# A change to a kernel

A Trainium2 kernel in raw Bass for eight cores. Each change is traced through the code before it is run; then its result is given, and at the end why.

## The inputs

From the reference program:

~~~python
kernel_name = 'mk_seq_postln_d2_jaxref_r8_5086c0'
~~~

The reference program's inputs, by name, type and shape, before any split over the cores:

~~~text
L0_attn_x: float32 [16, 256, 128]
L0_attn_log_A: float32 [128, 32]
L0_attn_B_w: float32 [32, 128]
L0_attn_B_b: float32 [32]
L0_attn_C_w: float32 [32, 128]
L0_attn_C_b: float32 [32]
L0_attn_D_skip: float32 [128]
L0_attn_dt_w: float32 [128, 128]
L0_attn_dt_b: float32 [128]
L0_ffn_w_freq_real: float32 [128, 128]
L0_ffn_w_freq_imag: float32 [128, 128]
L0_ffn_bias: float32 [128]
L1_attn_xk: float32 [4, 128, 128]
L1_attn_xv: float32 [4, 128, 128]
L1_attn_time_decay: float32 [128, 1]
L1_attn_time_first: float32 [128, 1]
L1_attn_time_mix_k: float32 [1, 1, 128]
L1_attn_time_mix_v: float32 [1, 1, 128]
L1_attn_time_mix_r: float32 [1, 1, 128]
L1_attn_Wk: float32 [128, 128]
L1_attn_Wv: float32 [128, 128]
L1_attn_Wr: float32 [128, 128]
L1_attn_Wo: float32 [128, 128]
L1_ffn_w_gate: float32 [352, 128]
L1_ffn_w_up: float32 [352, 128]
L1_ffn_w_down: float32 [128, 352]
~~~

## The kernel

This version passes the check below. Parts that the changes do not touch are left out, as marked.

~~~python
from contextlib import ExitStack
import numpy as np
import concourse.bass as bass
# ... lines 4 to 10 stand in the diff
CORES = 8
P = 128
BATCH, SEQ = 16, 256
NSEQ = BATCH // CORES
T = NSEQ * SEQ
NT = T // P
TPS = SEQ // P
NST = 32
DL = P // NST
NG = P // DL
QD = P // 32
FF = 352
FCH = [(0, 128), (128, 128), (256, 96)]
NFT = len(FCH)
QB = 16
WGU = 2 * NFT * P
# ... lines 27 to 40 stand in the diff
F_ID4 = F_DT + P
F_S0 = F_ID4 + 32
F_BC = F_S0 + QD * DL
F_X = F_BC + 2 * NST
F_RED = F_X + T
F_ID = F_RED + 60
F_END = F_ID + P
F_SECOND = F_X + SEQ
(W_FR, W_FI, W_COS, W_SIN, W_NSIN, W_K, W_V, W_R, W_O, W_CEN, W_G) = range(11)
NW = W_CEN + 1
# ... lines 51 to 55 left out
NI = len(ITEMS)
N0 = NI // NSEQ
BATCHES = [[i, i + 1] for i in range(0, NI, 2)]
BATCH_OF = [b for b, items in enumerate(BATCHES) for _ in items]
B0 = BATCH_OF[N0 - 1] + 1
# ... lines 61 to 68 left out
PREP_BANK = 7
UNITS = [(0, 0, TPS)] + [(1, t, 1) for t in range(TPS)]
NU = len(UNITS)
TILES_TO = [s * TPS + t0 + n for s, t0, n in UNITS]
UNIT_OF = [u for u, (_, _, n) in enumerate(UNITS) for _ in range(n)]
A_BANK, B_BANK = (7, 0, 2), (4, 1, 3)
V_BANK, V_COL = (Y_BANK[0], A_BANK[1], A_BANK[2]), (0, SEQ, SEQ)
G_BANK, UP_BANK = (7, 4, 0, 2), (5, 6, 1, 3)
def build(nc, first_in, mats, wq_in, out):
    with ExitStack() as ctx:
        def sb(name, shape, dt=F32):
            return ctx.enter_context(nc.sbuf_tensor(name, shape, dt))
        def sem(name):
            return ctx.enter_context(nc.semaphore(name))
        def sems(name, n=NU):
            return [sem(f"{name}{i}") for i in range(n)]
# ... lines 85 to 89 left out
        mat = sb("mat", [P, NW + 1, P])
        wq = sb("wq", [P, WQN])
# ... lines 92 to 96 left out
        nhalf = sb("nhalf", [P, TPS])
# ... lines 98 to 102 left out
        pq = sb("pq", [P, 2, P])
        mfftT = sb("mfftT", [P, P])
        mfftC = sb("mfftC", [P, P])
        cb_rep = sb("cb_rep", [P, P])
        woc = sb("woc", [P, P])
        wmix = sb("wmix", [P, 6, P])
        wgT = sb("wgT", [P, FF])
# ... lines 110 to 116 stand in the diff
        neg = sb("neg", [P, T])
        pos = sb("pos", [P, T])
        dtt = sb("dtt", [P, T])
        uu = sb("uu", [P, T])
        rest = sb("rest", [P, 2, T])
        part = sb("part", [P, 2, 3, T], BF16)
        du3 = sb("du3", [P, 2, QD, T], BF16)
# ... lines 124 to 131 left out
        squared = sb("squared", [P, 4, NSEQ, TPS, P])
        ss = both("ss", [P, 3, TPS])
        ve = both("ve", [P, 3, TPS])
        rstd = both("rstd", [P, 3, TPS])
        zc = both("zc", [P, TPS, P])
        x2 = both("x2", [P, TPS, P])
# ... lines 138 to 154 left out
        xam = both("xam", [P, SEQ // QB])
        xsc = both("xsc", [P, SEQ // QB])
        xri = both("xri", [P, SEQ // QB])
# ... lines 158 to 160 left out
        hg = tiles("hg", [P, FF])
        hv = tiles("hv", [P, FF])
        hn = tiles("hn", [P, FF])
        hgrid = tiles("hgrid", [P, FF], BF16)
        ham = tiles("ham", [P, FF // QB])
        hsc = tiles("hsc", [P, FF // QB])
        hri = tiles("hri", [P, FF // QB])
        hqT = tiles("hqT", [P, len(FCH) * P])
        ss4 = tiles("ss4", [P, 1])
        ve4 = tiles("ve4", [P, 1])
        rs4 = tiles("rs4", [P, 1])
        yo = tiles("yo", [P, P])
        bank = [ctx.enter_context(nc.psum_tensor(f"bank{i}", [P, T], F32)) for i in range(8)]
        s_first = sem("x0_vecs_dt_bc_loaded"); s_second = sem("x1_reduction_identity_loaded"); s_wq = sem("ffn_weights_loaded"); s_late = sem("late_mats_loaded")
        s_out = sem("out_stored")
# ... lines 176 to 181 stand in the diff
        hi_dt = sem("dt_parts_scalar"); hi_u = sem("u_parts_scalar")
        lo_dt = sem("dt_remainders"); lo_u = sem("u_remainders")
        moved = sem("parts_moved")
        dt_sp = sem("dt_spread"); u_sp = sem("u_spread"); decay_ok = sem("decay"); drive_ok = sem("drive")
        state_ok = sem("state"); read_g = sem("read_gpsimd"); read_v = sem("read_vector")
        red_ok = sem("batch_reduced")
        y_sb = sem("y_out"); l1_mm = sem("centred_product")
        sq1 = sem("norm1_squares"); rs1 = sem("norm1_rstd"); zc_ok = sem("fourier_rows")
        sq2 = sem("norm2_squares"); rs2 = sem("norm2_rstd"); x2_ok = sem("x2_rows")
        x2_tr = sem("x2_transposed"); x2T_ok = sem("x2_transposed_out")
        k_mm = sem("key_product"); v_mm = sem("value_product"); r_mm = sem("gate_product")
        k_min = sem("key_clamped"); kc_ok = sem("key_exp"); kce_ok = sem("key_first")
        kv_ok = sem("key_value"); kve_ok = sem("key_value_first"); sk_ok = sem("key_scan")
        skv_ok = sem("key_value_scan"); wk_ok = sem("denominator"); wkv_ok = sem("numerator")
        rec_ok = sem("denominator_inverse"); th_ok = sem("gate_tanh"); o1_ok = sem("gated_numerator")
        oT_ok = sem("time_mix"); z3_mm = sem("time_mix_rows")
        sq3 = sem("norm3_squares"); rs3 = sem("norm3_rstd"); x3_ok = sem("x3_rows")
        xq_v = sems("x_quant_vector"); xg_ok = sems("x_grid"); hgrid_ok = sems("h_grid", NT); xq_tr = sem("x_quant_transposed"); xqT_ok = sem("x_quant_out")
# ... lines 200 to 203 left out
        def blocks(a):
            return a.rearrange("p (b e) -> p b e", e=QB)
        def spread(s):
            return s.unsqueeze(2).to_broadcast([P, s.shape[1], QB])
# ... lines 208 to 211 left out
        def cols(u):
            _, t0, n = UNITS[u]
            return slice(t0 * P, (t0 + n) * P)
        def tiles_of(u):
            _, t0, n = UNITS[u]
            return range(t0, t0 + n)
        def seq_cols(s):
            return slice(s * SEQ, (s + 1) * SEQ)
# ... lines 220 to 224 left out
        def h_on_grid(t):
            return bank[UP_BANK[t]][:, 0:FF]
# ... lines 227 to 229 left out
        prepared = {}
        @block.sync
        def _(sp):
            sp.dma_start(first[:, 0:F_SECOND], first_in[:, 0:F_SECOND]).then_inc(s_first, 16)
            sp.dma_start(first[:, F_SECOND:], first_in[:, F_SECOND:]).then_inc(s_second, 16)
            sp.dma_start(wq[:, :], wq_in).then_inc(s_wq, 16)
            sp.dma_start(mat[:, W_FR:NW, :], mats[:, W_FR:NW, :]).then_inc(s_late, 16)
            for s in range(NSEQ):
                for j, (dt_done, u_done, n) in enumerate(((hi_dt, hi_u, 1), (hi_dt, hi_u, 2), (lo_dt, lo_u, 2))):
# ... lines 239 to 241 left out
                        sp.dma_start(du3[32 * j:32 * j + 32, :, q, seq_cols(s)],
                                     part[32 * q:32 * q + 32, :, j, seq_cols(s)]).then_inc(moved, 16)
            for t in range(NT):
                sp.wait_ge(yo_ok[t], 1)
                sp.dma_start(out[t * P:(t + 1) * P, :], yo[t][:, :]).then_inc(s_out, 16)
            sp.wait_ge(s_out, 16 * NT)
# ... lines 248 to 253 stand in the diff
                nc.gpsimd.memset(sk[s][:, 0:1], 0.0).then_inc(g_prep, 1)
                nc.gpsimd.memset(skv[s][:, 0:1], 0.0).then_inc(g_prep, 1)
            for a in av:
                nc.gpsimd.memset(seqs(a[:, :])[:, :, 0:1], 0.0).then_inc(g_prep, 1)
            pool.wait_ge(s_first, 16)
            nc.gpsimd.tensor_copy(bc_rep[:, :, :, :], w_bc.rearrange("p (a n) -> p a n", a=2).unsqueeze(2)
# ... lines 260 to 262 left out
            def lowest(s):
                c = seq_cols(s)
                for k, (hi, lo) in enumerate(((hi_dt, lo_dt), (hi_u, lo_u))):
                    pool.wait_ge(hi, 2 * s + 2)
                    pool.wait_ge(lo, 2 * s + 1)
                    nc.gpsimd.tensor_tensor(part[:, k, 2, c], rest[:, k, c], part[:, k, 1, c], ALU.subtract).then_inc(lo, 1)
            lowest(0)
            pool.wait_ge(c_ok, 1)
            def second_rest():
                c = seq_cols(1)
                for k, (whole, hi, lo) in enumerate(((dtt, hi_dt, lo_dt), (uu, hi_u, lo_u))):
                    pool.wait_ge(hi, 3)
                    nc.gpsimd.tensor_tensor(rest[:, k, c], whole[:, c], part[:, k, 0, c], ALU.subtract).then_inc(lo, 1)
            def second_dt_u():
# ... lines 277 to 279 left out
                nc.gpsimd.tensor_tensor(dtt[:, c], pos[:, c], neg[:, c], ALU.add).then_inc(dt_ok, 1)
                pool.wait_ge(dt_ok, 2)
                pool.wait_ge(s_second, 16)
                nc.gpsimd.tensor_tensor(uu[:, c], dtt[:, c], xt[:, c], ALU.mult).then_inc(u_ok, 1)
            def read(i):
                if i == N0:
# ... lines 286 to 289 left out
                nc.gpsimd.tensor_tensor(seqs(pp[i % NH][:, :]), seqs(hh[i % NH][:, :]), slots(crep, i),
                                        ALU.mult).then_inc(read_g, 1)
            def rsqrt(i, u, squares, done):
                s, t0, n = UNITS[u]
                w = slice(t0, t0 + n)
                pool.wait_ge(squares, TILES_TO[u])
                nc.gpsimd.tensor_scalar(ve[s][:, i, w], ss[s][:, i, w], 1.0 / P, LN_EPS, ALU.mult, ALU.add).then_inc(done, 1)
                pool.wait_ge(done, 2 * u + 1)
                nc.gpsimd.tensor_tensor(rstd[s][:, i, w], ve[s][:, i, w], nhalf[:, w], ALU.pow).then_inc(done, 1)
            def numerator(u):
# ... lines 300 to 302 left out
                nc.gpsimd.tensor_tensor(wkv[s][:, c], kve[s][:, c], skv[s][:, c], ALU.add).then_inc(wkv_ok, 1)
            def gated(u):
# ... lines 305 to 307 left out
                nc.gpsimd.tensor_tensor(o1[s][:, c], th[s][:, c], wkv[s][:, c], ALU.mult).then_inc(o1_ok, 1)
            def normalise_h(t):
                pool.wait_ge(h_v[t], 4)
                nc.gpsimd.tensor_tensor(blocks(hn[t][:, :]), blocks(hv[t][:, :]), spread(hri[t][:, :]),
                                        ALU.mult).then_inc(h_q[t], 1)
            def requantise_h(t):
# ... lines 314 to 324 stand in the diff
                nc.gpsimd.tensor_scalar(ve4[t][:, :], ss4[t][:, :], 1.0 / P, LN_EPS, ALU.mult, ALU.add).then_inc(rs4_ok[t], 1)
                pool.wait_ge(rs4_ok[t], 1)
                nc.gpsimd.tensor_tensor(rs4[t][:, :], ve4[t][:, :], nhalf[:, 0:1], ALU.pow).then_inc(rs4_ok[t], 1)
            for i in range(NI):
                if i not in VEC_READS:
                    read(i)
                if i == 3:
                    second_dt_u()
                if i == 5:
# ... lines 334 to 342 stand in the diff
                    rsqrt(1, 0, sq2, rs2)
            numerator(0)
            gated(0)
            rsqrt(0, 1, sq1, rs1)
            rsqrt(0, 2, sq1, rs1)
# ... lines 348 to 361 stand in the diff
            normalise_h(2)
            requantise_h(1)
            requantise_h(2)
            for t in range(NT):
                rsqrt4(t)
        @block.scalar
        def _(act):
            def step(ins, name):
                prepared[name] = len(prepared) + 1
                ins.then_inc(a_prep, 1)
# ... lines 372 to 374 left out
            def softplus(s):
                c = seq_cols(s)
                z = bank[PREP_BANK if s else Z_BANK][:, 0:SEQ]
                act.wait_ge(z_mm, s + 1)
                nc.scalar.activation(neg[:, c], z, ACT.Abs, bias=vec[:, V_DTB:V_DTB + 1]).then_inc(sp_abs, 1)
                act.wait_ge(sp_abs, 3 * s + 1)
                nc.scalar.activation(neg[:, c], neg[:, c], ACT.Exp, scale=-1.0).then_inc(sp_abs, 1)
                act.wait_ge(sp_abs, 3 * s + 2)
                nc.scalar.activation(neg[:, c], neg[:, c], ACT.Ln, bias=1.0).then_inc(sp_abs, 1)
            softplus(0)
            act.wait_ge(a_prep, prepared['minus A'])
            step(nc.scalar.activation(asc[:, :], asc[:, :], ACT.Copy, scale=-1.0), 'A')
            def decay(i):
# ... lines 388 to 391 left out
                for k, g in enumerate(ITEMS[i][0]):
                    ins = nc.scalar.activation(a[:, k, 1:SEQ], dt[:, k, 1:SEQ], ACT.Exp, scale=asc[:, g:g + 1])
                ins.then_inc(decay_ok, 1)
            def split_high(s):
                c = seq_cols(s)
                act.wait_ge(dt_ok, s + 1)
                nc.scalar.activation(part[:, 0, 0, c], dtt[:, c], ACT.Copy).then_inc(hi_dt, 1)
                act.wait_ge(u_ok, s + 1)
                nc.scalar.activation(part[:, 1, 0, c], uu[:, c], ACT.Copy).then_inc(hi_u, 1)
            def split_middle(s):
                c = seq_cols(s)
                act.wait_ge(lo_dt, 2 * s + 1)
                nc.scalar.activation(part[:, 0, 1, c], rest[:, 0, c], ACT.Copy).then_inc(hi_dt, 1)
                act.wait_ge(lo_u, 2 * s + 1)
                nc.scalar.activation(part[:, 1, 1, c], rest[:, 1, c], ACT.Copy).then_inc(hi_u, 1)
            def first_c():
                act.wait_ge(c_mm, 1)
                nc.scalar.activation(crep[:, seq_cols(0)], bank[C_BC][:, 0:SEQ], ACT.Identity,
                                     bias=vec[:, V_CB:V_CB + 1]).then_inc(c_ok, 1)
            def second_b_c():
                c = seq_cols(1)
                act.wait_ge(c_mm, 2)
                nc.scalar.activation(brep[:, c], bank[PREP_BANK][:, 0:SEQ], ACT.Identity,
                                     bias=vec[:, V_BB:V_BB + 1]).then_inc(b_ok, 1)
                nc.scalar.activation(crep[:, c], bank[PREP_BANK][:, SEQ:T], ACT.Identity,
                                     bias=vec[:, V_CB:V_CB + 1]).then_inc(c_ok, 1)
            def prep(g):
                if g == 1:
                    step(nc.scalar.activation(cst[:, C_D1:C_D1 + 1], vec[:, V_D:V_D + 1], ACT.Identity, bias=1.0), 'd plus 1')
                    act.wait_ge(s_second, 16)
                    act.wait_ge(a_prep, prepared['d plus 1'])
                    step(nc.scalar.activation(diag[:, :], ident, ACT.Copy, scale=cst[:, C_D1:C_D1 + 1]), 'diag')
                if g == 2:
                    step(nc.scalar.activation(cst[:, C_LAM0:C_LAM0 + 1], vec[:, V_DECAY:V_DECAY + 1], ACT.Exp), 'decay')
                    step(nc.scalar.activation(cst[:, C_FIRST:C_FIRST + 1], vec[:, V_FIRST:V_FIRST + 1], ACT.Exp), 'first')
                    step(nc.scalar.activation(cst[:, C_1MK:C_1MR + 1], vec[:, V_MK:V_MR + 1], ACT.Identity, scale=-1.0, bias=1.0), '1 - mix')
# ... lines 428 to 431 left out
                if g == 8:
                    act.wait_ge(a_prep, prepared['decay'])
                    step(nc.scalar.activation(cst[:, C_LAM:C_LAM + 1], cst[:, C_LAM0:C_LAM0 + 1], ACT.Exp, scale=-1.0), 'lam')
                    act.wait_ge(a_prep, prepared['lam'])
                    step(nc.scalar.activation(lam_row[:, :], zeros[:, :], ACT.Identity, bias=cst[:, C_LAM:C_LAM + 1]), 'lam row')
                    step(nc.scalar.activation(cst[:, C_EPS:C_EPS + 1], zeros[:, 0:1], ACT.Copy, bias=K_EPS), 'eps')
                    step(nc.scalar.activation(biasb[:, :], zeros[:, 0:P], ACT.Identity, bias=vec[:, V_BIAS:V_BIAS + 1]), 'bias')
                if g == 11:
                    act.wait_ge(p_prep, 1)
                    step(nc.scalar.activation(pq[:, :, :], bank[PREP_BANK][:, 0:2 * P].rearrange("p (a b) -> p a b", b=P),
                                              ACT.Copy, scale=1.0 / P), 'pq')
                if g == 13:
                    act.wait_ge(p_prep, 2)
                    step(nc.scalar.activation(mfftT[:, :], bank[PREP_BANK][:, 0:P], ACT.Copy), 'mfftT')
                if g == 15:
                    act.wait_ge(p_prep, 3)
                    step(nc.scalar.activation(mfftC[:, :], bank[PREP_BANK][:, 0:P], ACT.Copy), 'mfftC')
                if g == 17:
                    act.wait_ge(p_prep, 4)
                    step(nc.scalar.activation(mat[:, W_G, :], bank[PREP_BANK][:, 0:P], ACT.Copy), 'G')
                    step(nc.scalar.activation(cb_rep[:, :], bank[PREP_BANK][:, P:2 * P], ACT.Copy), 'cb')
                    step(nc.scalar.activation(woc[:, :], bank[PREP_BANK][:, 2 * P:3 * P], ACT.Copy, scale=0.5), 'woc')
                if 9 <= g < 12:
                    i = g - 9
                    if i == 0:
                        act.wait_ge(s_late, 16)
                    step(nc.scalar.activation(wmix[:, 2 * i, :], mat[:, W_K + i, :], ACT.Copy,
# ... lines 459 to 473 stand in the diff
                nc.scalar.activation(yT[s][:, c], bank[Y_BANK[s]][:, c], ACT.Copy).then_inc(y_sb, 1)
            def squares(i, u, src, done):
                s = UNITS[u][0]
                for k, t in enumerate(tiles_of(u)):
                    nc.scalar.activation(squared[:, i, s, t, :], src(k, t), ACT.Square,
                                         accum_out=ss[s][:, i, t:t + 1]).then_inc(done, 1)
            def squares1(u):
                act.wait_ge(l1_mm, u + 1)
                squares(0, u, lambda k, t: bank[A_BANK[u]][:, 2 * k * P:(2 * k + 1) * P], sq1)
            def squares2(u):
                act.wait_ge(zc_ok, TILES_TO[u])
                squares(1, u, lambda k, t: zc[UNITS[u][0]][:, t, :], sq2)
            def x2_rows(u):
                s = UNITS[u][0]
                act.wait_ge(rs2, 2 * u + 2)
                for t in tiles_of(u):
                    nc.scalar.activation(x2[s][:, t, :], zc[s][:, t, :], ACT.Copy, scale=rstd[s][:, 1, t:t + 1]).then_inc(x2_ok, 1)
            def x2_out(u):
                s, c = UNITS[u][0], cols(u)
                act.wait_ge(x2_tr, u + 1)
                nc.scalar.activation(x2T[s][:, c.start + 1:c.stop + 1], bank[A_BANK[u]][:, 0:c.stop - c.start],
                                     ACT.Copy).then_inc(x2T_ok, 1)
            def key(u):
# ... lines 497 to 500 left out
                nc.scalar.activation(kce[s][:, c], kc[s][:, c], ACT.Identity, bias=cst[:, C_EPS:C_EPS + 1],
                                     scale=cst[:, C_FIRST:C_FIRST + 1]).then_inc(kce_ok, 1)
            def gate(u):
                s, c = UNITS[u][0], cols(u)
                act.wait_ge(r_mm, u + 1)
                nc.scalar.activation(th[s][:, c], bank[B_BANK[u]][:, 0:c.stop - c.start], ACT.Tanh, scale=0.5).then_inc(th_ok, 1)
                act.wait_ge(th_ok, 2 * u + 1)
                nc.scalar.activation(th[s][:, c], th[s][:, c], ACT.Identity, bias=1.0).then_inc(th_ok, 1)
            def key_value_first(u):
                s, c = UNITS[u][0], cols(u)
                act.wait_ge(kv_ok, u + 1)
                nc.scalar.activation(kve[s][:, c], kv[s][:, c], ACT.Copy, scale=cst[:, C_FIRST:C_FIRST + 1]).then_inc(kve_ok, 1)
            def squares3(u):
                act.wait_ge(z3_mm, u + 1)
                squares(2, u, lambda k, t: tile(bank[A_BANK[u]][:, :], k), sq3)
            def x3_rows(u):
                s = UNITS[u][0]
                act.wait_ge(rs3, 2 * u + 2)
                for k, t in enumerate(tiles_of(u)):
                    nc.scalar.activation(tile(x3[s][:, :], t), tile(bank[A_BANK[u]][:, :], k), ACT.Copy,
                                         scale=rstd[s][:, 2, t:t + 1]).then_inc(x3_ok, 1)
            def x_grid(u):
                s, c = UNITS[u][0], cols(u)
                act.wait_ge(xq_v[u], 4)
                nc.scalar.activation(xg[s][:, c], x_quotient(u), ACT.Square, scale=SQ_SCALE).then_inc(xg_ok[u], 1)
            def h_grid(t):
                act.wait_ge(h_q[t], 1)
                nc.scalar.activation(hgrid[t][:, :], h_quotient(t), ACT.Square, scale=SQ_SCALE).then_inc(hgrid_ok[t], 1)
            def xq_out(u):
                s, c = UNITS[u][0], cols(u)
                act.wait_ge(xq_tr, u + 1)
                nc.scalar.activation(xqT[s][:, c], bank[B_BANK[u]][:, SEQ:SEQ + c.stop - c.start], ACT.Copy).then_inc(xqT_ok, 1)
            def silu(t):
                act.wait_ge(gu_mm[t], 1)
                nc.scalar.activation(hg[t][:, :], bank[G_BANK[t]][:, 0:FF], ACT.Silu).then_inc(hg_ok[t], 1)
            def h_out(t):
                act.wait_ge(h_tr[t], 1)
                nc.scalar.activation(hqT[t][:, 0:2 * P], bank[UP_BANK[t]][:, 0:2 * P], ACT.Copy).then_inc(hqT_ok[t], 1)
                nc.scalar.activation(hqT[t][0:96, 2 * P:3 * P], bank[UP_BANK[t]][0:96, 2 * P:3 * P], ACT.Copy).then_inc(hqT_ok[t], 1)
            def squares4(t):
                s, i = divmod(t, TPS)
                act.wait_ge(z4_mm[t], 1)
                nc.scalar.activation(squared[:, 3, s, i, :], bank[G_BANK[t]][:, 0:P], ACT.Square,
                                     accum_out=ss4[t][:, :]).then_inc(sq4[t], 1)
            def out_rows(t):
                act.wait_ge(rs4_ok[t], 2)
                nc.scalar.activation(yo[t][:, :], bank[G_BANK[t]][:, 0:P], ACT.Copy, scale=rs4[t][:, :]).then_inc(yo_ok[t], 1)
            split_high(0)
            act.wait_ge(a_prep, prepared['A'])
            for i in range(NI):
                decay(i)
                if i == 0:
                    split_middle(0)
                    first_c()
                if i == 7:
                    split_high(1)
                if i == 9:
                    split_middle(1)
# ... lines 559 to 564 stand in the diff
                    squares1(0)
                if i == N0 + 9:
                    squares2(0)
                if i == N0 + 10:
                    x2_rows(0)
            x2_out(0)
            key(0)
# ... lines 572 to 583 left out
            x2_rows(2)
            x2_out(2)
            key(1)
            key_value_first(1)
            gate(1)
            key(2)
            key_value_first(2)
# ... lines 591 to 597 stand in the diff
            x_grid(1)
            x3_rows(2)
            nc.scalar.preload_act_table_set("silu_and_others")
            x_grid(2)
# ... lines 602 to 608 stand in the diff
            silu(2)
            silu(3)
            h_out(0)
            h_grid(2)
            h_out(1)
            h_grid(3)
            squares4(0)
# ... lines 616 to 625 left out
        def _(dve):
# ... lines 627 to 631 left out
            def positive(s):
                c = seq_cols(s)
                dve.wait_ge(sp_abs, 3 * s + 1)
                nc.vector.tensor_scalar(pos[:, c], bank[PREP_BANK if s else Z_BANK][:, 0:SEQ], vec[:, V_DTB:V_DTB + 1], 0.0,
                                        ALU.add, ALU.max).then_inc(sp_pos, 1)
            def first_b():
                c = seq_cols(0)
                dve.wait_ge(b_mm, 1)
                nc.vector.tensor_scalar(brep[:, c], bank[B_BC][:, 0:SEQ], vec[:, V_BB:V_BB + 1], None,
                                        ALU.add).then_inc(b_ok, 1)
            def first_rest(k, whole, hi, lo):
                c = seq_cols(0)
                dve.wait_ge(hi, 1)
                nc.vector.tensor_tensor(rest[:, k, c], whole[:, c], part[:, k, 0, c], ALU.subtract).then_inc(lo, 1)
# ... lines 646 to 651 left out
            def first_dt_u():
                c = seq_cols(0)
                dve.wait_ge(sp_pos, 1)
                dve.wait_ge(sp_abs, 3)
                nc.vector.tensor_tensor(dtt[:, c], pos[:, c], neg[:, c], ALU.add).then_inc(dt_ok, 1)
                dve.wait_ge(dt_ok, 1)
                nc.vector.tensor_tensor(uu[:, c], dtt[:, c], xt[:, c], ALU.mult).then_inc(u_ok, 1)
            def weight_scales():
                dve.wait_ge(s_wq, 16)
# ... lines 661 to 667 stand in the diff
            first_dt_u()
            first_rest(0, dtt, hi_dt, lo_dt)
            first_b()
            first_rest(1, uu, hi_u, lo_u)
            selectors_by_part()
            def drive(i):
                if i == 0:
                    dve.wait_ge(b_ok, 1)
                if i == N0:
# ... lines 677 to 679 left out
                nc.vector.tensor_tensor(driven, driven, slots(brep, i), ALU.mult).then_inc(drive_ok, 1)
            def scan(i):
# ... lines 682 to 685 left out
                nc.vector.tensor_tensor_scan(hh[i % NH][:, :], av[i % NB][:, :], bank[U_BANK[i % NU_BANK]][:, :], 0.0,
                                             ALU.mult, ALU.add).then_inc(state_ok, 1)
            def read(i):
                dve.wait_ge(state_ok, i + 1)
                dve.wait_ge(c_ok, 1 if i < N0 else 2)
                if i >= NH:
# ... lines 692 to 709 stand in the diff
                for k, t in enumerate(tiles_of(u)):
                    nc.vector.scalar_tensor_tensor(zc[s][:, t, :], bank[A_BANK[u]][:, (2 * k + 1) * P:(2 * k + 2) * P],
                                                   rstd[s][:, 0, t:t + 1], cb_rep[:, :], ALU.mult, ALU.add).then_inc(zc_ok, 1)
            def clamp(u):
                s, c = UNITS[u][0], cols(u)
                dve.wait_ge(k_mm, u + 1)
                nc.vector.tensor_scalar(kc[s][:, c], bank[A_BANK[u]][:, 0:c.stop - c.start], K_CLAMP, None,
                                        ALU.min).then_inc(k_min, 1)
            def decayed_sum(u, total, values, done):
# ... lines 719 to 723 left out
                nc.vector.tensor_tensor_scan(total[s][:, c.start + 1:c.stop + 1], lam_row[:, c], values[s][:, c], start,
                                             ALU.mult, ALU.add).then_inc(done, 1)
# ... lines 726 to 728 left out
            def key_value(u):
# ... lines 730 to 732 left out
                nc.vector.tensor_tensor(kv[s][:, c], kc[s][:, c], bank[V_BANK[u]][:, V_COL[u]:V_COL[u] + c.stop - c.start],
                                        ALU.mult).then_inc(kv_ok, 1)
# ... lines 735 to 737 left out
            def denominator(u):
# ... lines 739 to 741 left out
                nc.vector.tensor_tensor(wk[s][:, c], kce[s][:, c], sk[s][:, c], ALU.add).then_inc(wk_ok, 1)
# ... lines 743 to 746 left out
            def time_mix(u):
# ... lines 748 to 750 left out
                nc.vector.tensor_tensor(oT[s][:, c], o1[s][:, c], rec[s][:, c], ALU.mult).then_inc(oT_ok, 1)
            def quantise_x(u, begin, end):
                s, c = UNITS[u][0], cols(u)
                b = slice(c.start // QB, c.stop // QB)
                for step in range(begin, end):
                    if step == 0:
                        dve.wait_ge(x3_ok, TILES_TO[u])
                    else:
                        dve.wait_ge(xq_v[u], step)
                    if step == 0:
                        ins = nc.vector.tensor_reduce(xam[s][:, b], blocks(x3[s][:, c]), AX.X, ALU.max,
                                                      apply_absolute_value=True)
                    if step == 1:
                        ins = nc.vector.tensor_scalar(xsc[s][:, b], xam[s][:, b], TIE_DOWN / 6.0, TIE_DOWN * 1e-12, ALU.mult, ALU.max)
                    if step == 2:
                        ins = nc.vector.reciprocal(xri[s][:, b], xsc[s][:, b])
                    if step == 3:
                        ins = nc.vector.tensor_tensor(blocks(x_quotient(u)), blocks(x3[s][:, c]), spread(xri[s][:, b]), ALU.mult)
                    if step == 4:
                        dve.wait_ge(xg_ok[u], 1)
                        ins = nc.vector.scalar_tensor_tensor(x_quotient(u), xg[s][:, c], SQ_BASE, x_quotient(u), ALU.add, ALU.add)
                    if step == 5:
                        ins = nc.vector.scalar_tensor_tensor(xn[s][:, c], xg[s][:, c], SQ_BASE, x_quotient(u), ALU.add, ALU.subtract)
                    if step == 6:
                        ins = nc.vector.tensor_tensor(blocks(xq[s][:, c]), blocks(xn[s][:, c]), spread(xsc[s][:, b]), ALU.mult)
                    ins.then_inc(xq_v[u], 1)
            def hidden(t, begin, end):
                for step in range(begin, end):
                    if step == 0:
                        dve.wait_ge(hg_ok[t], 1)
                        ins = nc.vector.tensor_tensor(hv[t][:, :], hg[t][:, :], bank[UP_BANK[t]][:, 0:FF], ALU.mult)
                    else:
                        dve.wait_ge(h_v[t], step)
                    if step == 1:
                        ins = nc.vector.tensor_reduce(ham[t][:, :], blocks(hv[t][:, :]), AX.X, ALU.max,
                                                      apply_absolute_value=True)
                    if step == 2:
                        ins = nc.vector.tensor_scalar(hsc[t][:, :], ham[t][:, :], TIE_DOWN / 6.0, TIE_DOWN * 1e-12, ALU.mult, ALU.max)
# ... lines 789 to 791 left out
            def quotient_h(t):
                dve.wait_ge(h_v[t], 4)
                nc.vector.tensor_tensor(blocks(h_quotient(t)), blocks(hv[t][:, :]), spread(hri[t][:, :]),
                                        ALU.mult).then_inc(h_q[t], 1)
            def round_h(t):
                dve.wait_ge(hgrid_ok[t], 1)
                nc.vector.scalar_tensor_tensor(h_on_grid(t), hgrid[t][:, :], SQ_BASE, h_quotient(t), ALU.add,
                                               ALU.add).then_inc(h_v[t], 1)
                dve.wait_ge(h_v[t], 5)
                nc.vector.scalar_tensor_tensor(hn[t][:, :], hgrid[t][:, :], SQ_BASE, h_on_grid(t), ALU.add,
                                               ALU.subtract).then_inc(h_v[t], 1)
            def rescale_h(t):
                dve.wait_ge(h_v[t], 6)
                nc.vector.tensor_tensor(blocks(hv[t][:, :]), blocks(hn[t][:, :]), spread(hsc[t][:, :]),
                                        ALU.mult).then_inc(h_s[t], 1)
# ... lines 807 to 810 left out
            for i in range(1, NI):
# ... lines 812 to 821 left out
                    clamp(0)
                    if i in VEC_READS:
                        read(i)
                if i == N0 + 6:
                    fourier_rows(0)
            key_scan(0)
            key_value(0)
# ... lines 829 to 840 stand in the diff
            key_value(1)
            denominator(1)
            clamp(2)
            key_value_scan(1)
            inverse(1)
            key_value(2)
# ... lines 847 to 872 left out
        def _(pe):
# ... lines 874 to 876 left out
            for _ in range(14):
# ... lines 878 to 884 left out
            for _ in range(2):
                mm(bank[Y_BANK[0]][:, :], idle[:, 0:P], idle[:, :])
            def spread_to(o, i, src, each, stacked):
                groups, s = ITEMS[i]
                c = seq_cols(s)
                for k, g in enumerate(groups):
# ... lines 891 to 900 left out
            def spread_item(i):
# ... lines 902 to 914 left out
                if i == N0:
# ... lines 916 to 926 left out
            def skip():
                pe.wait_ge(a_prep, prepared['diag'])
# ... lines 929 to 932 left out
            def reduce_batch(b):
# ... lines 934 to 939 left out
                for i in BATCHES[b]:
                    groups, s = ITEMS[i]
                    for k, g in enumerate(groups):
# ... lines 943 to 946 left out
            def second_dt():
                pe.wait_ge(s_second, 16)
                pe.wait_ge(b_ok, 1)
                mm(bank[PREP_BANK][:, 0:SEQ], w_dt, xt[:, seq_cols(1)]).then_inc(z_mm, 1)
            def second_b_c():
                pe.wait_ge(sp_abs, 4)
                pe.wait_ge(sp_pos, 2)
                mm(bank[PREP_BANK][:, 0:SEQ], w_b, xt[:, seq_cols(1)]).then_inc(b_mm, 1)
                mm(bank[PREP_BANK][:, SEQ:T], w_c, xt[:, seq_cols(1)]).then_inc(c_mm, 1)
            def weights(o, parts, by=ident):
                for at, n, src, m in parts:
                    ins = mm(o[0:n, at:at + m], src, by[0:m, 0:m])
                ins.then_inc(p_prep, 1)
            def prep(g):
                o = bank[PREP_BANK]
# ... lines 962 to 965 left out
                if g == 10:
                    pe.wait_ge(s_late, 16)
                    pe.wait_ge(c_ok, 2)
                    mm(o[:, 0:P], mat[:, W_FR, :], mat[:, W_COS, :], True, False)
                    mm(o[:, 0:P], mat[:, W_FI, :], mat[:, W_SIN, :], False, True)
                    mm(o[:, P:2 * P], mat[:, W_FI, :], mat[:, W_COS, :], True, False)
                    mm(o[:, P:2 * P], mat[:, W_FR, :], mat[:, W_NSIN, :], False, True).then_inc(p_prep, 1)
                if g == 12:
                    pe.wait_ge(a_prep, prepared['pq'])
                    mm(o[:, 0:P], mat[:, W_COS, :], pq[:, 0, :], True, False)
                    mm(o[:, 0:P], mat[:, W_NSIN, :], pq[:, 1, :], False, False)
                    mm(o[:, 0:P], ident, ident, False, True).then_inc(p_prep, 1)
                if g == 14:
                    pe.wait_ge(a_prep, prepared['mfftT'])
                    mm(o[:, 0:P], mfftT[:, :], mat[:, W_CEN, :]).then_inc(p_prep, 1)
                if g == 16:
                    pe.wait_ge(a_prep, prepared['mfftC'])
# ... lines 983 to 998 stand in the diff
                if u == 0:
                    pe.wait_ge(a_prep, prepared['woc'])
                for k, t in enumerate(tiles_of(u)):
                    ins = mm(bank[A_BANK[u]][:, 2 * k * P:(2 * k + 2) * P], tile(yT[s][:, :], t),
                             mat[:, W_CEN:W_G + 1, :].rearrange("p a d -> p (a d)"))
                ins.then_inc(l1_mm, 1)
            def x2_transpose(u):
                s = UNITS[u][0]
                pe.wait_ge(x2_ok, TILES_TO[u])
                for k, t in enumerate(tiles_of(u)):
                    ins = nc.tensor.transpose(tile(bank[A_BANK[u]][:, :], k), x2[s][:, t, :], ident)
# ... lines 1010 to 1018 left out
            def key_product(u):
                c = cols(u)
                pe.wait_ge(x2T_ok, u + 1)
                product(0, bank[A_BANK[u]][:, 0:c.stop - c.start], u, k_mm)
# ... lines 1023 to 1025 left out
            def keep_warm(n, b):
                for _ in range(n):
                    mm(bank[b][:, :], idle[:, 0:P], idle[:, :])
            def time_mix_rows(u):
                s = UNITS[u][0]
                pe.wait_ge(kv_ok, u + 1)
                for k, t in enumerate(tiles_of(u)):
                    o = tile(bank[A_BANK[u]][:, :], k)
                    mm(o, x2T[s][:, 1 + t * P:1 + (t + 1) * P], mat[:, W_CEN, :], True, False)
# ... lines 1035 to 1037 left out
                ins.then_inc(z3_mm, 1)
            def xq_transpose(u):
                s = UNITS[u][0]
                pe.wait_ge(xq_v[u], X_STEPS)
                for k, t in enumerate(tiles_of(u)):
                    ins = nc.tensor.transpose(bank[B_BANK[u]][:, SEQ + k * P:SEQ + (k + 1) * P], tile(xq[s][:, :], t), ident)
                ins.then_inc(xq_tr, 1)
# ... lines 1045 to 1051 stand in the diff
                pe.wait_ge(h_s[t], 1)
                for j, (f, n) in enumerate(FCH):
                    ins = nc.tensor.transpose(bank[UP_BANK[t]][0:n, j * P:(j + 1) * P], hv[t][:, f:f + n], ident)
                ins.then_inc(h_tr[t], 1)
            def down(t):
                s, i = divmod(t, TPS)
                o = bank[G_BANK[t]][:, 0:P]
# ... lines 1059 to 1061 left out
                for j, (f, n) in enumerate(FCH):
                    ins = mm(o, hqT[t][0:n, j * P:(j + 1) * P], wdT[0:n, j, :], False, j == len(FCH) - 1)
                ins.then_inc(z4_mm[t], 1)
            summed = 0
            for i in range(NI):
                spread_item(i)
                if i == 3:
                    skip()
                prep(i)
# ... lines 1071 to 1079 stand in the diff
            for b in range(summed, len(BATCHES)):
                reduce_batch(b)
            gate_product(0)
            centred(1)
            centred(2)
            keep_warm(4, Y_BANK[1])
            time_mix_rows(0)
            keep_warm(5, Y_BANK[1])
            x2_transpose(1)
            keep_warm(1, Y_BANK[1])
            value_product(1)
            key_product(1)
            x2_transpose(2)
            gate_product(1)
# ... lines 1094 to 1100 stand in the diff
            xq_transpose(0)
# ... lines 1102 to 1108 stand in the diff
            pe.wait_ge(h_v[0], 1)
            keep_warm(6, G_BANK[0])
            h_transpose(0)
            pe.wait_ge(h_v[1], 1)
            keep_warm(5, G_BANK[1])
            h_transpose(1)
            down(0)
            down(1)
            keep_warm(5, UP_BANK[0])
            h_transpose(2)
            keep_warm(2, UP_BANK[0])
# ... lines 1120 to 1134 left out
def layout(v):
# ... lines 1136 to 1143 left out
    slots = {W_CEN: centre,
# ... lines 1145 to 1147 left out
    wq = np.zeros((P, WQN), np.float32)
    for i, n in enumerate(("L1_ffn_w_gate", "L1_ffn_w_up")):
        for j, (f, m) in enumerate(FCH):
            wq[0:m, (i * NFT + j) * P:(i * NFT + j + 1) * P] = a(n)[f:f + m]
    wq[:, WGU:] = a("L1_ffn_w_down")
    head = np.concatenate([vecs, a("L0_attn_dt_w").T, id4,
                           ident.reshape(P, QD, P // QD)[:, :, 0:DL].reshape(P, QD * DL), a("L0_attn_B_w").T, a("L0_attn_C_w").T], axis=1)
    return {"mats": mats, "wq": wq}, head, np.concatenate([red, ident], axis=1)
# ... lines 1156 to 1168 left out
~~~

## The check

Each version is built for the chip and then run in the instruction-level simulator with its race detector on. The run must end, and the outputs must be finite and agree with the reference within bounds. A version can fail by a data race, a semaphore race, a deadlock, NaN or inf, wrong values, a read of memory that it has not written, or a refusal by the build. The simulator fills memory that was never written with NaN and refuses most reads of bytes that still belong to an earlier tile.

## Change 1, to the kernel above

~~~diff
--- before.py
+++ after.py
@@ -4,7 +4,6 @@
 from concourse import mybir
 F32 = mybir.dt.float32
 BF16 = mybir.dt.bfloat16
-I32 = mybir.dt.int32
 ALU = mybir.AluOpType
 ACT = mybir.ActivationFunctionType
 AX = mybir.AxisListType
@@ -27,14 +26,12 @@
 WQN = WGU + FF
 LN_EPS = 1e-5
 K_CLAMP, K_EPS = 60.0, 1e-8
-EXP_MASK = 0x7F800000
 X_STEPS = 7
-HALF_DOWN = 1.0 - 2.0 ** -24
-MAGIC = 1.5 * 2.0 ** 22
 SQ_SCALE = (2.0 ** 22 / 6.0) ** 0.5
 SQ_BASE = 171.0 * 2.0 ** 15
 TIE_DOWN = 1.0 + 2.0 ** -22
 VEC_QUOTIENTS = (3,)
+W_CUT = WQN // 2
 (V_DTB, V_BB, V_CB, V_D, V_DECAY, V_FIRST, V_MK, V_MV, V_MR, V_BIAS, V_LOGA) = range(11)
 NV = V_LOGA + NG
 F_DT = NV
@@ -110,7 +107,8 @@
         wuT = sb("wuT", [P, FF])
         wdT = sb("wdT", [P, len(FCH), P])
         wn = sb("wn", [P, WQN])
-        wp = sb("wp", [P, WQN])
+        wgrid = sb("wgrid", [P, WQN], BF16)
+        base = sb("base", [P, 1])
         wam = sb("wam", [P, WQN // QB])
         wsc = sb("wsc", [P, WQN // QB])
         wri = sb("wri", [P, WQN // QB])
@@ -176,6 +174,7 @@
         idle_ok = sem("idle_operand"); g_prep = sem("gpsimd_prep"); a_prep = sem("scalar_prep"); v_prep = sem("vector_prep")
         p_prep = sem("tensor_prep")
         sel_v = sem("selectors_vector"); selp_v = sem("selectors_by_part"); bc_g = sem("bc_weights_repeated"); sel_g = sem("selectors_gpsimd"); w_steps = sem("weight_quant_vector"); w_pool = sem("weight_quant_gpsimd")
+        w_grid = sem("weight_grid"); base_ok = sem("grid_base")
         z_mm = sem("dt_product"); b_mm = sem("b_product"); c_mm = sem("c_product")
         sp_abs = sem("softplus_scalar"); sp_pos = sem("softplus_positive"); dt_ok = sem("dt_ready")
         u_ok = sem("u_ready"); b_ok = sem("b_ready"); c_ok = sem("c_ready")
@@ -248,6 +247,7 @@
         @block.gpsimd
         def _(pool):
             nc.gpsimd.memset(nhalf[:, :], -0.5).then_inc(g_prep, 1)
+            nc.gpsimd.memset(base[:, :], SQ_BASE).then_inc(base_ok, 1)
             nc.gpsimd.memset(zeros[:, :], 0.0).then_inc(g_prep, 1)
             for s in range(NSEQ):
                 nc.gpsimd.memset(x2T[s][:, 0:1], 0.0).then_inc(g_prep, 1)
@@ -314,11 +314,23 @@
                 pool.wait_ge(h_v[t], 6)
                 nc.gpsimd.tensor_tensor(blocks(hv[t][:, :]), blocks(hn[t][:, :]), spread(hsc[t][:, :]),
                                         ALU.mult).then_inc(h_s[t], 1)
-            def back_on_scales(begin, end):
-                c, b = slice(begin, end), slice(begin // QB, end // QB)
-                pool.wait_ge(w_steps, 6)
-                nc.gpsimd.tensor_tensor(wn[:, c], wn[:, c], wp[:, c], ALU.subtract).then_inc(w_pool, 1)
-                pool.wait_ge(w_pool, 4 if begin else 2)
+            def half(h):
+                return slice(h * W_CUT, (h + 1) * W_CUT), slice(h * W_CUT // QB, (h + 1) * W_CUT // QB)
+            def weights_over_scale(h):
+                c, b = half(h)
+                pool.wait_ge(w_steps, 3)
+                nc.gpsimd.tensor_tensor(blocks(wn[:, c]), blocks(wq[:, c]), spread(wri[:, b]), ALU.mult).then_inc(w_pool, 1)
+            def weights_on_grid(h):
+                c, _ = half(h)
+                pool.wait_ge(w_grid, 2)
+                nc.gpsimd.tensor_tensor(wn[:, c], wn[:, c], wgrid[:, c], ALU.add).then_inc(w_pool, 1)
+            def weights_rounded(h):
+                c, _ = half(h)
+                pool.wait_ge(w_pool, 3 + h)
+                nc.gpsimd.tensor_tensor(wn[:, c], wgrid[:, c], wn[:, c], ALU.subtract).then_inc(w_pool, 1)
+            def weights_back(h):
+                c, b = half(h)
+                pool.wait_ge(w_pool, 5 + h)
                 nc.gpsimd.tensor_tensor(blocks(wq[:, c]), blocks(wn[:, c]), spread(wsc[:, b]), ALU.mult).then_inc(w_pool, 1)
             def rsqrt4(t):
                 pool.wait_ge(sq4[t], 1)
@@ -334,9 +346,15 @@
                     second_rest()
                 if i == 7:
                     lowest(1)
-                if i == 10:
-                    pool.wait_ge(w_steps, 3)
-                    nc.gpsimd.tensor_tensor(blocks(wn[:, :]), blocks(wq[:, :]), spread(wri[:, :]), ALU.mult).then_inc(w_pool, 1)
+                for h in range(2):
+                    if i == 8 + h:
+                        weights_over_scale(h)
+                    if i == 12 + 2 * h:
+                        weights_on_grid(h)
+                    if i == 16 + 2 * h:
+                        weights_rounded(h)
+                    if i == 20 + h:
+                        weights_back(h)
                 if i == N0 + 4:
                     rsqrt(0, 0, sq1, rs1)
                 if i == N0 + 6:
@@ -348,14 +366,12 @@
             rsqrt(1, 1, sq2, rs2)
             rsqrt(2, 0, sq3, rs3)
             rsqrt(1, 2, sq2, rs2)
-            back_on_scales(0, WGU)
             numerator(1)
             gated(1)
             numerator(2)
             gated(2)
             rsqrt(2, 1, sq3, rs3)
             rsqrt(2, 2, sq3, rs3)
-            back_on_scales(WGU, WQN)
             normalise_h(0)
             normalise_h(1)
             requantise_h(0)
@@ -459,15 +475,25 @@
                                               scale=vec[:, V_MK + i:V_MK + i + 1]), f'mix {2 * i}')
                     step(nc.scalar.activation(wmix[:, 2 * i + 1, :], mat[:, W_K + i, :], ACT.Copy,
                                               scale=cst[:, C_1MK + i:C_1MK + i + 1]), f'mix {2 * i + 1}')
-            def gate_up_weights():
-                for o, b, name, n in ((wgT, UP_BANK[0], 'wgT', 5), (wuT, G_BANK[0], 'wuT', 6)):
-                    act.wait_ge(p_prep, n)
-                    step(nc.scalar.activation(o[:, :], bank[b][:, 0:FF], ACT.Copy, scale=-1.0 / TIE_DOWN), name)
-            def down_weights():
-                act.wait_ge(p_prep, 7)
-                for j, (_, n) in enumerate(FCH):
-                    step(nc.scalar.activation(wdT[0:n, j, :], bank[A_BANK[1]][0:n, j * P:(j + 1) * P], ACT.Copy,
-                                              scale=-1.0 / TIE_DOWN), f'wdT {j}')
+            def weights_grid(step_no):
+                if step_no == 0:
+                    act.wait_ge(w_pool, 2)
+                    nc.scalar.activation(wgrid[:, :], wn[:, :], ACT.Square, scale=SQ_SCALE).then_inc(w_grid, 1)
+                if step_no == 1:
+                    act.wait_ge(w_grid, 1)
+                    act.wait_ge(base_ok, 1)
+                    nc.scalar.activation(wgrid[:, :], wgrid[:, :], ACT.Identity, bias=base[:, :]).then_inc(w_grid, 1)
+            def weights_out(n):
+                act.wait_ge(p_prep, n)
+                o = bank[PREP_BANK]
+                if n == 5:
+                    step(nc.scalar.activation(wgT[:, :], o[:, 0:FF], ACT.Copy, scale=TIE_DOWN ** -2), 'wgT')
+                if n == 6:
+                    step(nc.scalar.activation(wuT[:, :], o[:, 0:FF], ACT.Copy, scale=TIE_DOWN ** -2), 'wuT')
+                if n == 7:
+                    for j, (_, m) in enumerate(FCH):
+                        step(nc.scalar.activation(wdT[0:m, j, :], o[0:m, j * P:(j + 1) * P], ACT.Copy,
+                                                  scale=TIE_DOWN ** -2), f'wdT {j}')
             def y_out(u):
                 s, c = UNITS[u][0], cols(u)
                 act.wait_ge(red_ok, (B0, len(BATCHES))[s])
@@ -559,6 +585,12 @@
                 if i == N0 - 2:
                     nc.scalar.preload_act_table_set("exp_and_others")
                 prep(i)
+                if i == 11:
+                    weights_grid(0)
+                if i == 12:
+                    weights_grid(1)
+                if i in (N0 + 11, N0 + 13, N0 + 15):
+                    weights_out(5 + (i - N0 - 11) // 2)
                 if i == N0 + 4:
                     y_out(0)
                 if i == N0 + 5:
@@ -591,7 +623,6 @@
             gate(2)
             x_grid(0)
             squares3(1)
-            gate_up_weights()
             x3_rows(1)
             squares3(2)
             xq_out(0)
@@ -602,7 +633,6 @@
             silu(0)
             silu(1)
             xq_out(1)
-            down_weights()
             xq_out(2)
             h_grid(0)
             h_grid(1)
@@ -661,7 +691,7 @@
                 nc.vector.tensor_reduce(wam[:, :], blocks(wq[:, :]), AX.X, ALU.max,
                                         apply_absolute_value=True).then_inc(w_steps, 1)
                 dve.wait_ge(w_steps, 1)
-                nc.vector.tensor_scalar(wsc[:, :], wam[:, :], 1.0 / 6.0, 1e-12, ALU.mult, ALU.max).then_inc(w_steps, 1)
+                nc.vector.tensor_scalar(wsc[:, :], wam[:, :], TIE_DOWN / 6.0, TIE_DOWN * 1e-12, ALU.mult, ALU.max).then_inc(w_steps, 1)
                 dve.wait_ge(w_steps, 2)
                 nc.vector.reciprocal(wri[:, :], wsc[:, :]).then_inc(w_steps, 1)
             positive(0)
@@ -692,18 +722,6 @@
                     dve.wait_ge(red_ok, BATCH_OF[i - NH] + 1)
                 nc.vector.tensor_tensor(seqs(pp[i % NH][:, :]), seqs(hh[i % NH][:, :]), slots(crep, i),
                                         ALU.mult).then_inc(read_v, 1)
-            def rounded_weights(step):
-                if step == 0:
-                    dve.wait_ge(w_pool, 1)
-                    nc.vector.tensor_single_scalar(wp[:, :].bitcast(I32), wn[:, :].bitcast(I32), EXP_MASK,
-                                                   ALU.bitwise_and).then_inc(w_steps, 1)
-                if step == 1:
-                    dve.wait_ge(w_steps, 4)
-                    nc.vector.tensor_scalar(wp[:, :], wp[:, :], 1.0, MAGIC, ALU.max, ALU.mult).then_inc(w_steps, 1)
-                if step == 2:
-                    dve.wait_ge(w_steps, 5)
-                    nc.vector.scalar_tensor_tensor(wn[:, :], wn[:, :], HALF_DOWN, wp[:, :], ALU.mult,
-                                                   ALU.add).then_inc(w_steps, 1)
             def fourier_rows(u):
                 s = UNITS[u][0]
                 dve.wait_ge(rs1, 2 * u + 2)
@@ -829,12 +847,9 @@
             denominator(0)
             key_value_scan(0)
             inverse(0)
-            rounded_weights(0)
             time_mix(0)
             fourier_rows(1)
-            rounded_weights(1)
             fourier_rows(2)
-            rounded_weights(2)
             quantise_x(0, 0, 4)
             clamp(1)
             key_scan(1)
@@ -983,16 +998,17 @@
                     mm(o[:, 0:P], mat[:, W_CEN, :], mfftC[:, :])
                     mm(o[:, P:2 * P], biasb[:, :], mat[:, W_CEN, :])
                     mm(o[:, 2 * P:3 * P], mat[:, W_O, :], mat[:, W_CEN, :]).then_inc(p_prep, 1)
-            def gate_up_transposes():
-                pe.wait_ge(w_pool, 3)
-                pe.wait_ge(x3_ok, TILES_TO[0])
-                weights(bank[UP_BANK[0]], [(f, P, wq[0:n, j * P:(j + 1) * P], n) for j, (f, n) in enumerate(FCH)])
-                weights(bank[G_BANK[0]], [(f, P, wq[0:n, (NFT + j) * P:(NFT + j + 1) * P], n) for j, (f, n) in enumerate(FCH)])
-            def down_transposes():
-                pe.wait_ge(w_pool, 5)
-                pe.wait_ge(x3_ok, TILES_TO[1])
-                weights(bank[A_BANK[1]], [(j * P, n, wq[:, WGU + f:WGU + f + n], P) for j, (f, n) in enumerate(FCH)],
-                        mat[:, W_CEN, :])
+            def weight_transposes(n):
+                o = bank[PREP_BANK]
+                pe.wait_ge(w_pool, 8)
+                pe.wait_ge(zc_ok, TILES_TO[0])
+                if n > 5:
+                    pe.wait_ge(a_prep, prepared['wgT' if n == 6 else 'wuT'])
+                if n < 7:
+                    at = (n - 5) * NFT
+                    weights(o, [(f, P, wq[0:m, (at + j) * P:(at + j + 1) * P], m) for j, (f, m) in enumerate(FCH)])
+                else:
+                    weights(o, [(j * P, m, wq[:, WGU + f:WGU + f + m], P) for j, (f, m) in enumerate(FCH)], mat[:, W_CEN, :])
             def centred(u):
                 s = UNITS[u][0]
                 pe.wait_ge(y_sb, u + 1)
@@ -1045,7 +1061,6 @@
             def gate_up(t):
                 s, i = divmod(t, TPS)
                 pe.wait_ge(xqT_ok, UNIT_OF[t] + 1)
-                pe.wait_ge(a_prep, prepared['wuT'] if t < TPS else len(prepared))
                 mm(bank[G_BANK[t]][:, 0:FF], tile(xqT[s][:, :], i), wgT[:, :])
                 mm(bank[UP_BANK[t]][:, 0:FF], tile(xqT[s][:, :], i), wuT[:, :]).then_inc(gu_mm[t], 1)
             def h_transpose(t):
@@ -1071,9 +1086,12 @@
                 while summed < len(BATCHES) and BATCHES[summed][-1] + RED_LAG <= i:
                     reduce_batch(summed)
                     summed += 1
+                if i in (N0 + 10, N0 + 12, N0 + 14):
+                    weight_transposes(5 + (i - N0 - 10) // 2)
                 if i == N0 + 5:
                     pe.wait_ge(a_prep, prepared['woc'])
                     centred(0)
+            pe.wait_ge(a_prep, len(prepared))
             x2_transpose(0)
             key_product(0)
             value_product(0)
@@ -1094,7 +1112,6 @@
             value_product(2)
             key_product(2)
             gate_product(2)
-            gate_up_transposes()
             keep_warm(3, Y_BANK[1])
             time_mix_rows(1)
             time_mix_rows(2)
@@ -1102,7 +1119,6 @@
             gate_up(0)
             gate_up(1)
             xq_transpose(1)
-            down_transposes()
             gate_up(2)
             xq_transpose(2)
             gate_up(3)
~~~

### Trace

1. Hunks in order.
 - Constants: `I32`, `EXP_MASK`, `HALF_DOWN`, `MAGIC` go; `W_CUT = WQN // 2` comes.
 - SBUF: `wp` is replaced by bf16 `wgrid` [P, WQN] and `base` [P, 1].
 - Semaphores `w_grid`, `base_ok` are new.
 - GpSimd: memset of `base`; `back_on_scales` becomes four steps per half at i = 8, 9, 12, 14, 16, 18, 20, 21.
 - ScalarE: `weights_grid` at i = 11, 12; `weights_out` at N0+11, +13, +15, replacing two late evacuations.
 - VectorE: `wsc` gains `TIE_DOWN`; `rounded_weights` goes.
 - TensorE: `weight_transposes` in bank 7 at N0+10, +12, +14; `pe.wait_ge(a_prep, len(prepared))` after the loop; `gate_up` loses its a_prep wait.

2. Sizes. WQN = 2·3·128 + 352 = 1120, W_CUT = 560, 560/16 = 35. The halves are columns 0:560 and 560:1120, scales 0:35 and 35:70, so nothing is cut inside a block. SBUF per partition falls by 4480 bytes and grows by 2240 plus a small `base`. `ITEMS` is left out, but an item fills T = 512 columns with 256-wide groups and NG = 32, which suggests NI = 32, N0 = 16; N0+15 = 31 is then the last trip.

3. `w_pool` values. Over scale gives 1, 2; on grid 3, 4; rounded 5, 6; back 7, 8. `pool.wait_ge(w_pool, 3 + h)` wants 3 or 4, the matching `weights_on_grid`; `5 + h` wants the matching `weights_rounded`. All increments come from one engine. The Trainium skill's GpSimd page warns that consecutive Pool instructions are no barrier between cores; each dependent step here has a wait. `weights_on_grid(0)` waits for w_grid 2, which follows ScalarE's w_pool 2 wait, so `wn` is whole. The in-place write of `wn` cannot overtake the ScalarE read, since w_grid 1 came after that read. Closed.

4. Does `wgrid` have its source in time? Step 0 writes it, step 1 waits for `w_grid` 1 and `base_ok` 1, then rewrites it in place. `base` is written whole by the memset, and its own semaphore leaves the `g_prep` count alone. GpSimd reads only SBUF, fp32 with bf16, and no PSUM operand is added there.

5. Values: does rounding the shifted square to bf16 spoil the grid? SQ_BASE = 171·2^15 = 5603328, representable with eight significant bits. The square term is x²·699050.67. The sum crosses 2^23 at x² = 3.984 and 2^24 at x² = 15.984. Bf16 spacing is 2^15 below 2^23, 2^16 up to 2^24, 2^17 above. The crossing therefore moves to about x = 1.99 and 3.99 for positive x. With B exactly 2^23 or 2^24, a negative x drops into the finer binade, up to about |x| = 2.01 and 4.01.
 A crossing is harmless between 1.75 and 2.25, and between 3.5 and 4.5, because both step sizes round to 2 or to 4 there. At |x| = 6 the sum is about 30.8 million, below 2^25. B is a multiple of every step, so B + x rounds to step 0.5, 1 or 2 as fp4 needs. The subtraction is exact.

6. Sign and scale. `wgrid - (wn + wgrid)` gives minus q, times wsc which carries TIE_DOWN. Activations also carry minus q and TIE_DOWN. The two signs cancel, so the factor changes from -1/TIE_DOWN to +TIE_DOWN**-2. Gate, up and down all use the new factor. The tie nudge now sits in `wri`, through `wsc`, as for x and h. Zero padding rows give x = 0 and stay 0. Values close.

7. Bank 7. `centred(0)` at i = 21 writes it; `squares1(0)` and `fourier_rows(0)` read it. `pe.wait_ge(zc_ok, TILES_TO[0])` waits for zc_ok 2. `fourier_rows` waits for rs1 2, which follows sq1 2, so both readers have ended.
 p_prep is 1 to 4 from g = 10, 12, 14, 16, then 5, 6, 7. Product 6 waits for `wgT`, product 7 for `wuT`, so a write never meets ScalarE's read. After the loop, `len(prepared)` covers all three wdT copies before `x2_transpose(0)` refills bank 7. No further `step` call is printed after the ScalarE loop.
 Shapes: 352 columns for gate and up; 384 for down with 96 rows in the last slice, and the copy reads just `o[0:m, ...]`. `w_pool` 8 covers both halves of `wq`; `W_CEN` came with s_late, waited at g = 10.

8. Do the new waits close a cycle? GpSimd at i = 8 needs w_steps 3; the call of `weight_scales` is left out, so its exact place is unseen. The wait moved from i = 10 to 8, after read(8). ScalarE at 11 needs GpSimd through trip 9, whose reads need decays already issued. GpSimd at 12 needs ScalarE through trip 12, likewise behind spreads that TensorE issues first.
 TensorE at 26 needs GpSimd trip 21 and VectorE trip 22. Those need spreads up to about 22, already issued, and `centred(0)`, issued at 21. ScalarE at 25 and 26 needs rs2, from GpSimd trip 22. TensorE at 28 needs ScalarE trip 27, whose spread is issued; at 30 it needs trip 29; after the loop it needs trip 31. The last reduces sit behind that final wait, but decay(31) needs only an older scan through its slots, so the printed lines form no cycle. Slot counts are left out.

9. Removed waits. Does `gate_up` still order `wgT` and its banks? The post-loop a_prep wait precedes it on TensorE. t = 0, 1 wait for xqT_ok 1: bank 7's reads by `x3_rows(0)` and bank 4's by `xq_out(0)` come earlier on ScalarE. Bank 0 for t = 2 was read by `x3_rows(1)` before `xq_out(1)`; t = 3 uses banks 2 and 3 behind xqT_ok 3. Value products end at kv_ok, waited in `time_mix_rows`. No printed wait asks w_steps for more than 3.

10. Weighing. No certain fault appears. The riskiest access is the reuse of bank 7 for weight transposes between `centred(0)` and `x2_transpose(0)`; zc_ok 2 closes its front and `len(prepared)` its back. What remains is the unseen place of `weight_scales` and the slot depths. The forecast is a pass.

Verdict before the run: it passes the check (chance of passing: 83 in 100).

### Result

The version passed the check. It also gave the right result on a Trainium2 chip.

## Why change 1 passed

A near version deadlocked:

~~~text
DeadlockException: Deadlock detected!
simulate(): machine quiescent with 41 timeline(s) still parked — deadlock:
  core 0 I-1211: parked on SemWait { wait: SyncWait { sync_type: semaphore, id: 134, ant_name: Some("decay"), wait_mode: sem_ge_imm, wait_value: Some(10), wait_reg: None }, receive_overhead_ns: 29 }
  core 0 I-155: parked on SemWait { wait: SyncWait { sync_type: semaphore, id: 127, ant_name: Some("dt_parts_scalar"), wait_mode: sem_ge_imm, wait_value: Some(4), wait_reg: None }, receive_overhead_ns: 8 }
[cut]
~~~

From that version to this one:

~~~diff
--- before.py
+++ after.py
@@ -348,11 +348,11 @@
                     lowest(1)
                 for h in range(2):
-                    if i == 6 + h:
+                    if i == 8 + h:
                         weights_over_scale(h)
-                    if i == 10 + 2 * h:
+                    if i == 12 + 2 * h:
                         weights_on_grid(h)
-                    if i == 14 + 2 * h:
+                    if i == 16 + 2 * h:
                         weights_rounded(h)
-                    if i == 18 + 2 * h:
+                    if i == 20 + h:
                         weights_back(h)
                 if i == N0 + 4:
@@ -586,7 +586,7 @@
                     nc.scalar.preload_act_table_set("exp_and_others")
                 prep(i)
-                if i == 8:
+                if i == 11:
                     weights_grid(0)
-                if i == 9:
+                if i == 12:
                     weights_grid(1)
                 if i in (N0 + 11, N0 + 13, N0 + 15):
~~~

The tightest place is the ScalarE wait in `weights_grid(0)`, `act.wait_ge(w_pool, 2)`. That count is posted by `weights_over_scale(1)`. On Pool it stands behind `lowest(1)` at `if i == 7:`, whose wait `pool.wait_ge(hi, 2 * s + 2)` asks `hi_dt` for 4. The fourth `hi_dt` increment comes from `split_middle(1)`, which ScalarE issues at `if i == 9:`.

The near version called `weights_grid(0)` at `if i == 8:`, ahead of that. ScalarE then waited for Pool's second product, Pool (in trip 7, before that product) for `hi_dt` 4, and `hi_dt` 4 for ScalarE's trip 9. `decay(8)` posts decay 9 before the blocked call, so `decay(9)` never issues. The message fits this: a wait on `decay` for 10, which follows from the stalled ScalarE, and one on `dt_parts_scalar` for 4. The second may be Pool's or a `sync` DMA's, whose wait lines are left out; ScalarE's own wait is not among the lines kept of the message.

Here `if i == 11:` puts the call after `split_middle(1)`, which breaks the cycle. Moving `weights_over_scale` from trips 6 and 7 to 8 and 9 alone would not: the call at 8 would still precede trip 9 (not run). The rule comes from the code: each engine's program meets its waits in order, and the message shows the standstill.

The trace in hindsight. Step 8 decided it, but for ScalarE trip 11 it named only "whose reads need decays already issued". It missed `lowest(1)` in Pool trip 7, which needs `hi_dt` 4 from ScalarE trip 9; that edge is what the near version closed into a cycle.

Step 8 is also false in "ScalarE at 25 and 26 needs rs2": trip 25 calls `squares2(0)`, which waits for `zc_ok` 2; only `x2_rows(0)` in trip 26 waits for `rs2`.

Step 2's NI = 32 was inferred from the left-out `ITEMS`; step 8 left the call of `weight_scales` and the slot depths open. The passing run shows that these cause no deadlock there.

To carry over. When a new cross-engine wait is placed in an unrolled loop, list every wait that the producing engine meets before its increment, including other work in the same trip, and check that the waiting engine issues what those waits need earlier in its own order.
